# A change to a kernel

A Trainium2 kernel in raw Bass. Each change is traced through the code before it is run; then its result is given, and at the end why.

## The inputs

The reference program's inputs, by name, type and shape:

~~~text
dense_ctx: float32 [2048, 16]
ids: int32 [2048, 16]
tbl_0: float32 [1000, 256]
tbl_1: float32 [1000, 256]
tbl_2: float32 [1250, 256]
tbl_3: float32 [12500, 256]
tbl_4: float32 [1000, 256]
tbl_5: float32 [1250, 256]
tbl_6: float32 [1250, 256]
tbl_7: float32 [1000, 256]
tbl_8: float32 [1000, 256]
tbl_9: float32 [12500, 256]
tbl_10: float32 [1000, 256]
tbl_11: float32 [1000, 256]
tbl_12: float32 [12500, 256]
tbl_13: float32 [12500, 256]
tbl_14: float32 [12500, 256]
tbl_15: float32 [1000, 256]
W_top1: float32 [64, 512]
b_top1: float32 [512]
W_top2: float32 [512, 256]
b_top2: float32 [256]
W_top3: float32 [256, 1]
L0_rec_Ws: float32 [3, 16, 256]
L0_rec_bs: float32 [3, 16]
~~~

## The kernel

This version passes the check below. Lines that stand in the diff are not repeated here, as marked.

~~~python
# ... lines 1 to 7 stand in the diff
NB = B // P
NC = E // P
FB = 4
NK = F // FB
COLS = F * P
BANK = FB * P
PIECE = FB * BANK
# ... lines 15 to 33 stand in the diff
def turn(t, k, c):
    return NK * NC * t + NC * block_order(t).index(k) + c + 1
def pair(t, f, g, c):
    return NP * t + PAIRS.index((f, g, c)) + 1
# ... lines 38 to 61 stand in the diff
    ctx = ExitStack()
    with ctx:
        def sb(name, shape, dt=f32):
            return ctx.enter_context(nc.sbuf_tensor(name, shape, dt))
        def sem(name):
            return ctx.enter_context(nc.semaphore(name))
        gathered = sb("gathered", [P, 2, F, E])
        xt = sb("xt", [P, 2, NC, COLS])
        squares = sb("squares", [P, NC, COLS])
# ... lines 71 to 91 stand in the diff
        bt2 = sb("bt2", [P, 2])
        h1 = sb("h1", [P, 4, WIDE])
# ... lines 94 to 107 stand in the diff
        pair_done = sem("pair_done")
        first_inner_ready = sem("first_inner_ready")
        inner_ready = sem("inner_ready")
        inner_done = sem("inner_done")
        squares_ready = sem("squares_ready")
# ... lines 113 to 139 stand in the diff
            return ap.rearrange("p (f b) -> p f b", f=FB).unsqueeze(2).to_broadcast([P, FB, FB, P])
        def over_f(ap):
            return ap.rearrange("p (g b) -> p g b", g=FB).unsqueeze(1).to_broadcast([P, FB, FB, P])
        def piece(ap):
            return ap.rearrange("p (f g b) -> p f g b", f=FB, g=FB)
        def inner_product(engine, t, d, k0):
            x = xt[:, t % 2, :, :].rearrange("p c (k n) -> p c k n", k=NK)[:, :, k0:, :]
            n = P * (FB - d)
            into = inner[:, :, k0:, min(d, 2) - 1, :]
            into = into[:, :, :, 2 * P:3 * P] if d == 3 else into[:, :, :, 0:n]
            return engine.tensor_tensor(into, x[:, :, :, 0:n], x[:, :, :, P * d:P * d + n], ALU.mult)
        @block.gpsimd
        def _(pool):
            pool.wait_ge(idx_loaded, 16)
            def gather(t):
                for k in block_order(t):
                    if t >= 2:
                        pool.wait_ge(block_done, turn(t - 2, k, NC - 1))
                    for f in range(FB * k, FB * (k + 1)):
                        pool.indirect_dma_start(
                            out=gathered[:, t % 2, f, :], out_offset=None, in_=tables[f],
                            in_offset=bass.IndirectOffsetOnAxis(ap=idx[:, F * t + f:F * t + f + 1].bitcast(u32),
                                                                axis=0),
                        ).then_inc(rows_loaded[t % 2][k], 16)
            def inner_products(t):
                pool.wait_ge(xt_ready, NK * NC * (t + 1))
                pool.wait_ge(inner_done, t)
                for d in range(1, FB):
                    inner_product(nc.gpsimd, t, d, 0).then_inc(inner_ready, 1)
            for t in range(3):
                gather(t)
            for t in range(1, NB):
                inner_products(t)
                if t + 2 < NB:
                    gather(t + 2)
        @block.sync
        def _(sp):
# ... lines 177 to 210 stand in the diff
                f, g, c = PAIRS[n]
                dve.wait_ge(xt_ready, max(turn(t, f, c), turn(t, g, c)))
                if NP * t + n >= RING:
                    dve.wait_ge(pair_done, NP * t + n - RING + 1)
                nc.vector.tensor_tensor(piece(prods[:, (NP * t + n) % RING, :]), over_f(x_bank(g, c)[:, :]),
# ... lines 216 to 242 stand in the diff
            def evacuate(t, k, c):
                act.wait_ge(block_done, turn(t, k, c))
                if t >= 2 and k == 0 and c == 0:
                    act.wait_ge(pair_ready, NP * (t - 1))
                    act.wait_ge(inner_ready, (FB - 1) * (t - 2))
                if t >= 1 and k == 0 and c == 0:
                    act.wait_ge(u_done, t)
                nc.scalar.activation(columns(t, k, c), x_bank(k, c)[:, :], ACT.Copy).then_inc(xt_ready, 1)
            def square(t):
                if t:
                    act.wait_ge(squares_done, t)
                for c in range(NC):
                    nc.scalar.activation(squares[:, c, :], xt[:, t % 2, c, :], ACT.Square).then_inc(squares_ready, 1)
            def clip(t, group):
                n = clipped(t, group) - 1
                if group == "squares":
                    act.wait_ge(squares_done, t + 1)
                elif group == "inner":
                    act.wait_ge(inner_done, t + 1)
                else:
                    act.wait_ge(pair_done, NP * t + 4 * ("ABC".index(group) + 1))
                if n >= RELUS:
                    act.wait_ge(added, n - RELUS + 1)
                width = {"squares": 2 * P, "inner": 3 * P}.get(group, BANK)
                bank = ps_misc if group in ("squares", "inner") else ps_pairs
                once = group == "squares"
# ... lines 269 to 300 stand in the diff
                    done = nc.scalar.activation(y[0:1, 0:width], bank[0:1, 0:width], ACT.Copy)
                done.then_inc(top_ready, 1)
# ... lines 303 to 359 stand in the diff
        def _(pe):
            pe.wait_ge(ident_loaded, 16)
            def transposes(t, k, c):
                r = t % 2
                pe.wait_ge(rows_loaded[r][k], 16 * FB * (t // 2 + 1))
                if k == 2:
                    pe.wait_ge(xt_ready, turn(t, 0, c))
                elif k == 3:
                    pe.wait_ge(pair_ready, pair(t, 0, 1, c))
                elif t:
                    pe.wait_ge(pair_ready, pair(t - 1, k + 1, k + 2, c))
                for i in range(FB):
                    last = nc.tensor.transpose(x_bank(k, c)[:, P * i:P * (i + 1)],
                                               gathered[:, r, FB * k + i, P * c:P * (c + 1)], ident[:])
                last.then_inc(block_done, 1)
            def misc_free(t, what):
                if what == "u":
                    if t:
                        pe.wait_ge(clip_ready, clipped(t - 1, "inner"))
                elif what == "squares":
                    pe.wait_ge(u_ready, t + 1)
                else:
                    pe.wait_ge(clip_ready, clipped(t, "squares"))
            def contract(t, n):
                part, group = n // 2 % 2, n // 4
                c = n % NC
                pe.wait_ge(pair_ready, NP * t + n + 1)
                if n % 4 == 0 and (t or group):
                    pe.wait_ge(clip_ready, clipped(t, "ABC"[group - 1]) if group else clipped(t - 1, "C"))
                for q in range(FB):
                    last = nc.tensor.matmul(ps_pairs[ROWS * q:ROWS * (q + 1), :], w0_sb[:, part, c, :],
                                            prods[:, (NP * t + n) % RING, BANK * q:BANK * (q + 1)],
                                            start=(part == c == 0), stop=(part == 1 and c == NC - 1))
                last.then_inc(pair_done, 1)
            def contract_squares(t):
                misc_free(t, "squares")
                for c in range(NC):
                    pe.wait_ge(squares_ready, NC * t + c + 1)
                    for part in range(2):
                        for q in range(FB):
                            f = FB * q + 2 * part
                            last = nc.tensor.matmul(ps_misc[ROWS * q:ROWS * (q + 1), 0:2 * P], w0_sb[:, part, c, :],
                                                    squares[:, c, P * f:P * (f + 2)],
                                                    start=(part == c == 0), stop=(part == 1 and c == NC - 1))
                last.then_inc(squares_done, 1)
# ... lines 405 to 411 stand in the diff
                else:
                    pe.wait_ge(first_inner_ready, FB - 1)
                for part in range(2):
                    for c in range(NC):
                        for q in range(FB):
                            last = nc.tensor.matmul(ps_misc[ROWS * q:ROWS * (q + 1), 0:3 * P], w0_sb[:, part, c, :],
                                                    inner[:, c, q, part, :],
                                                    start=(part == c == 0), stop=(part == 1 and c == NC - 1))
                last.then_inc(inner_done, 1)
# ... lines 421 to 589 stand in the diff
    import numpy as np
    import concourse.bacc as bacc
    from concourse import mybir as mb
    from concourse.bass_utils import run_bass_kernel_spmd
    f4 = np.float32
    get = lambda n: np.asarray(inputs[n])
    Ws, bs = get("L0_rec_Ws"), get("L0_rec_bs")
    wt = Ws.reshape(L, O, NC, P).transpose(3, 2, 0, 1)
# ... lines 598 to 634 stand in the diff
        "b_top2": np.ascontiguousarray(get("b_top2").reshape(2, P).T),
    }
    nc = bacc.Bacc("TRN2", target_bir_lowering=False, num_devices=1)
    aps = [nc.dram_tensor(f"in_{n}", a.shape, mb.dt.from_np(a.dtype), kind="ExternalInput").ap()
           for n, a in arrays.items()]
    out = nc.dram_tensor("out_y", (NB, P), mb.dt.float32, kind="ExternalOutput").ap()
    tower(nc, aps[:F], *aps[F:], out)
    r = run_bass_kernel_spmd(nc, [{f"in_{n}": a for n, a in arrays.items()}], core_ids=[0])
    return np.asarray(r.results[0]["out_y"]).reshape(B, 1)
~~~

## The check

Each version is built for the chip and then run in the instruction-level simulator with its race detector on. The run must end, and the outputs must be finite and agree with the reference within bounds. A version can fail by a data race, a semaphore race, a deadlock, NaN or inf, wrong values, a read of memory that it has not written, or a refusal by the build. The simulator fills memory that was never written with NaN and refuses most reads of bytes that still belong to an earlier tile.

## Change 1, to the kernel above

~~~diff
--- before.py
+++ after.py
@@ -1,7 +1,6 @@
 import concourse.bass as bass
 from concourse import mybir
 from contextlib import ExitStack
-from itertools import chain
 B, F, E, L, O = 2048, 16, 256, 3, 16
 DENSE, H1, H2 = 16, 512, 256
 P = 128
@@ -15,19 +14,20 @@
 ROWS = 2 * O
 FF = F * F
 LAST = NB - 1
-STEPS = NB + 1
 PAIRS = [(f, g, c) for f, g in ((0, 1), (0, 2), (1, 2), (0, 3), (1, 3), (2, 3)) for c in range(NC)]
 NP = len(PAIRS)
-RING = 4
-ZRING = 2
-NZ = NK
+RING = 5
+ZRING = 3
+HALF = O // 2
+NZ = 4
+LAYER_AFTER = (2, 3, 8, 10)
+NIN = L * O + DENSE
 GROUPS = ["A", "squares", "B", "inner", "C"]
 NG = len(GROUPS)
 RELUS = 2
-CHUNKS = [(0, 4), (4, 4), (8, 4), (12, 2), (14, 1), (15, 1)]
+CHUNKS = [(0, 4), (4, 4), (8, 4), (12, 2), (14, 2)]
 NCHUNK = len(CHUNKS)
-NJOBS = 7
-SHARE = 3
+NJOBS = 8
 WIDE = 4 * P
 def block_order(t):
     return (0, 1, 2, 3) if t == 0 else (0, 2, 1, 3)
@@ -38,24 +38,13 @@
 def clipped(t, group):
     return NG * t + GROUPS.index(group) + 1
 def top_jobs(t):
-    size = [1] * 4 + [4] * 2 + [2]
     jobs = []
-    for n, (first, tiles) in enumerate(CHUNKS):
-        start = first + tiles + 2
-        if tiles == 4:
-            jobs += [(n, j, size[j]) for j in range(NJOBS) if t == min(NB, start + max(0, j - 3))]
-        elif t == start and t < STEPS + 1:
-            jobs += [(n, j, size[j]) for j in range(NJOBS)]
+    for n, (first, tiles) in enumerate(CHUNKS[:-1]):
+        start = first + tiles + 1 if n < NCHUNK - 2 else NB
+        jobs += [(n, j) for j in range(NJOBS) if t == min(NB, start + max(0, j - 4))]
     return jobs
-def moves(s):
-    z0 = [(0, O, s)] if s < NB else []
-    z1 = [(ROWS * q + O, O, s - 1) for q in range(1, FB)] if 1 <= s <= NB else []
-    z2 = [(ROWS * q, O, s - 2) for q in range(1, FB)] if 2 <= s <= NB else []
-    return z0 + z1 + z2
-def moved(s):
-    return 16 * sum(len(moves(i)) for i in range(s + 1))
-def tower(nc, tables, ids, dense, w0, wu, bias0, bias12, identity, pick0, pick12, select, w_top1, w_top2, w_top3,
-          b_top1, b_top2, out):
+def tower(nc, tables, ids, dense, w0, wu, bias0, bias12, identity, pick0, w_top1, w_top2, w_top3, b_top1, b_top2,
+          out):
     f32, i32, u32 = mybir.dt.float32, mybir.dt.int32, mybir.dt.uint32
     ALU = mybir.AluOpType
     ACT = mybir.ActivationFunctionType
@@ -71,21 +60,19 @@
         prods = sb("prods", [P, RING, PIECE])
         inner = sb("inner", [P, NC, NK, 2, 3 * P])
         relus = sb("relus", [P, RELUS, BANK])
-        u_sb = sb("u_sb", [P, 2, BANK])
+        u_sb = sb("u_sb", [P, 2, L - 1, O, F])
         zprods = sb("zprods", [P, ZRING, PIECE])
-        zs = sb("zs", [P, 2, P])
-        ztop = sb("ztop", [P, NB, P])
+        zt = sb("zt", [P, NB, NIN])
+        ztop = sb("ztop", [NIN, WIDE])
         idx = sb("idx", [P, NB * F], i32)
         w0_sb = sb("w0_sb", [P, 2, NC, ROWS])
-        wu_sb = sb("wu_sb", [P, 2, NC, ROWS])
+        wu_sb = sb("wu_sb", [P, NC, ROWS])
         bias0_sb = sb("bias0_sb", [P, 1])
         bias0x2 = sb("bias0x2", [P, 1])
-        bias12_sb = sb("bias12_sb", [P, 1])
+        bias12_sb = sb("bias12_sb", [P, 2 * O])
         ident = sb("ident", [P, P])
-        pick0_sb = sb("pick0_sb", [P, ROWS])
-        pick12_sb = sb("pick12_sb", [P, ROWS])
-        select_sb = sb("select_sb", [P, F, P])
-        wt1 = sb("wt1", [P, 2, H1])
+        pick0_sb = sb("pick0_sb", [P, O])
+        wt1 = sb("wt1", [NIN, H1])
         wt2 = sb("wt2", [P, 4, H2])
         wt3 = sb("wt3", [P, 2, ROWS])
         bt1 = sb("bt1", [P, 4])
@@ -94,14 +81,13 @@
         h2 = sb("h2", [P, 2, WIDE])
         y = sb("y", [1, WIDE])
         ps = [ctx.enter_context(nc.psum_tensor(f"ps{i}", [P, BANK], f32)) for i in range(8)]
-        ps_x, ps_pairs, ps_misc, ps_z, ps_sum = ps[0:4], ps[4], ps[5], ps[6], ps[7]
+        ps_x, ps_pairs, ps_misc, ps_z = ps[0:4], ps[4], ps[5], ps[6:8]
         idx_loaded = sem("idx_loaded")
         ident_loaded = sem("ident_loaded")
         consts_loaded = sem("consts_loaded")
         top_loaded = sem("top_loaded")
         rows_loaded = [[sem(f"rows_loaded{r}{k}") for k in range(NK)] for r in range(2)]
         bias_ready = sem("bias_ready")
-        sum_cleared = sem("sum_cleared")
         block_done = sem("block_done")
         xt_ready = sem("xt_ready")
         pair_ready = sem("pair_ready")
@@ -113,27 +99,21 @@
         squares_done = sem("squares_done")
         clip_ready = sem("clip_ready")
         added = sem("added")
-        zs_ready = sem("zs_ready")
         u_done = sem("u_done")
         u_ready = sem("u_ready")
-        cleared = sem("cleared")
         dense_loaded = sem("dense_loaded")
-        z_moved = sem("z_moved")
-        z_done = sem("z_done")
         zprods_ready = sem("zprods_ready")
-        zclip_ready = sem("zclip_ready")
-        zadded = sem("zadded")
+        zsummed = sem("zsummed")
+        z1_ready = sem("z1_ready")
         top_done = sem("top_done")
         top_ready = sem("top_ready")
         stored = sem("stored")
         block = ctx.enter_context(nc.Block())
-        NCONST, NTOP = 7, 5
+        NCONST, NTOP = 5, 5
         def x_bank(k, c):
             return ps_x[c if k % 2 == 0 else NC + c]
-        def z_bank(s, i):
-            return ps_z if i == 0 or s < NB - 1 else ps_x[i - 1]
         def top_bank(n, j):
-            return (ps_misc, ps_pairs, *ps_x, ps_z)[j] if n == NCHUNK - 1 else ps_misc
+            return (ps_misc, *ps_x, ps_misc, ps_pairs, ps_misc)[j] if n >= NCHUNK - 2 else ps_misc
         def columns(t, k, c):
             return xt[:, t % 2, c, BANK * k:BANK * (k + 1)]
         def over_g(ap):
@@ -177,34 +157,22 @@
             sp.dma_start(idx[:], ids).then_inc(idx_loaded, 16)
             sp.dma_start(ident[:], identity).then_inc(ident_loaded, 16)
             for dst, src in ((w0_sb[:], w0), (wu_sb[:], wu), (bias0_sb[:], bias0), (bias12_sb[:], bias12),
-                             (pick0_sb[:], pick0), (pick12_sb[:], pick12), (select_sb[:], select)):
+                             (pick0_sb[:], pick0)):
                 sp.dma_start(dst, src).then_inc(consts_loaded, 16)
-            sp.wait_ge(cleared, 1)
-            sp.dma_start(ztop[O:ROWS, :, :], dense).then_inc(dense_loaded, 16)
+            sp.dma_start(zt[:, :, L * O:NIN], dense).then_inc(dense_loaded, 16)
             for dst, src in ((wt1[:], w_top1), (wt2[:], w_top2), (wt3[:], w_top3), (bt1[:], b_top1),
                              (bt2[:], b_top2)):
                 sp.dma_start(dst, src).then_inc(top_loaded, 16)
-            def move_z(s):
-                sp.wait_ge(zs_ready, s + 1)
-                for row, rows, t in moves(s):
-                    sp.dma_start(ztop[row:row + rows, t, :], zs[row:row + rows, s % 2, :]).then_inc(z_moved, 16)
             def store(n):
                 first, tiles = CHUNKS[n]
                 sp.wait_ge(top_ready, NJOBS * (n + 1))
                 sp.dma_start(out[first:first + tiles, :].rearrange("a p -> (a p)").unsqueeze(0),
                              y[:, 0:P * tiles]).then_inc(stored, 16)
-            for t in range(NB + 2):
-                if t:
-                    move_z(t - 1)
-                for n, j, _ in top_jobs(t):
-                    if j == NJOBS - 1:
-                        store(n)
-            store(NCHUNK - 1)
+            for n in range(NCHUNK):
+                store(n)
             sp.wait_ge(stored, 16 * NCHUNK)
         @block.vector
         def _(dve):
-            nc.vector.memset(ps_sum[:, 0:P], 0.0).then_inc(sum_cleared, 1)
-            nc.vector.memset(ztop[:, LAST, :], 0.0).then_inc(cleared, 1)
             dve.wait_ge(consts_loaded, 16 * NCONST)
             nc.vector.tensor_tensor(bias0x2[:], bias0_sb[:], bias0_sb[:], ALU.add).then_inc(bias_ready, 1)
             def product(t, n):
@@ -216,27 +184,31 @@
                                         over_g(columns(t, f, c)), ALU.mult).then_inc(pair_ready, 1)
             def layer_product(s, i):
                 n = NZ * s + i
-                dve.wait_ge(u_ready, s + 1)
-                dve.wait_ge(z_done, n + 1)
+                layer, half = i // 2, i % 2
+                if layer == 0:
+                    dve.wait_ge(u_ready, s + 1)
+                    dve.wait_ge(added, NG * (s + 1))
+                else:
+                    dve.wait_ge(z1_ready, s + 1)
                 if n >= ZRING:
-                    dve.wait_ge(zadded, n - ZRING + 1)
-                nc.vector.tensor_tensor(piece(zprods[:, n % ZRING, :]), over_f(z_bank(s, i)[:, :]),
-                                        over_g(u_sb[:, s % 2, :]), ALU.mult).then_inc(zprods_ready, 1)
+                    dve.wait_ge(zsummed, n - ZRING + 1)
+                z = ps_z[s % 2][:, O * layer:O * (layer + 1)]
+                u = u_sb[:, s % 2, layer, HALF * half:HALF * (half + 1), :]
+                into = zprods[:, n % ZRING, :].rearrange("p (o g f) -> p o g f", o=HALF, g=F)
+                nc.vector.tensor_tensor(into, z.unsqueeze(1).unsqueeze(3).to_broadcast([P, HALF, F, F]),
+                                        u.unsqueeze(2).to_broadcast([P, HALF, F, F]),
+                                        ALU.mult).then_inc(zprods_ready, 1)
             for t in range(NB):
-                for i in range(NZ):
-                    product(t, 2 * i)
-                    product(t, 2 * i + 1)
-                    if t:
-                        layer_product(t - 1, i)
-                if t == 0:
-                    dve.wait_ge(xt_ready, NK * NC)
-                    for d in range(1, FB):
-                        inner_product(nc.vector, 0, d, 0).then_inc(first_inner_ready, 1)
-                for n in range(2 * NZ, NP):
+                for n in range(NP):
+                    if t == 0 and n == 2 * NZ:
+                        dve.wait_ge(xt_ready, NK * NC)
+                        for d in range(1, FB):
+                            inner_product(nc.vector, 0, d, 0).then_inc(first_inner_ready, 1)
                     product(t, n)
-            for s in (NB - 1, NB):
-                for i in range(NZ):
-                    layer_product(s, i)
+                    if t and n in LAYER_AFTER:
+                        layer_product(t - 1, LAYER_AFTER.index(n))
+            for i in range(NZ):
+                layer_product(LAST, i)
         @block.scalar
         def _(act):
             act.wait_ge(bias_ready, 1)
@@ -269,32 +241,37 @@
                 nc.scalar.activation(relus[:, n % RELUS, 0:width], bank[:, 0:width], ACT.Relu,
                                      bias=(bias0_sb if once else bias0x2)[:, 0:1],
                                      scale=1.0 if once else 2.0).then_inc(clip_ready, 1)
-            def keep_sums(s):
-                act.wait_ge(sum_cleared, 1)
-                act.wait_ge(added, NG * min(s + 1, NB))
-                if s:
-                    act.wait_ge(zadded, NZ * s)
-                if s >= 2:
-                    act.wait_ge(z_moved, moved(s - 1))
-                nc.scalar.activation(zs[:, s % 2, :], ps_sum[:, 0:P], ACT.Copy).then_inc(zs_ready, 1)
             def keep_u(s):
                 act.wait_ge(u_done, s + 1)
                 if s >= 2:
                     act.wait_ge(zprods_ready, NZ * (s - 1))
-                nc.scalar.activation(u_sb[:, s % 2, :], ps_misc[:, :], ACT.Copy).then_inc(u_ready, 1)
-            def layer_clip(s, i):
+                nc.scalar.activation(u_sb[:, s % 2, :, :, :], ps_misc[:, :].rearrange("p (f l o) -> p l o f", f=F, l=2),
+                                     ACT.Copy).then_inc(u_ready, 1)
+            def layer_sum(s, i):
                 n = NZ * s + i
+                layer, half = i // 2, i % 2
                 act.wait_ge(zprods_ready, n + 1)
-                z = zprods[:, n % ZRING, :]
-                nc.scalar.activation(z, z, ACT.Relu, bias=bias12_sb[:, 0:1]).then_inc(zclip_ready, 1)
+                for m in range(HALF):
+                    o = O * layer + HALF * half + m
+                    z = zprods[:, n % ZRING, FF * m:FF * (m + 1)]
+                    last = nc.scalar.activation(z, z, ACT.Relu, bias=bias12_sb[:, o:o + 1],
+                                                accum_out=zt[:, s, O + o:O + o + 1])
+                last.then_inc(zsummed, 1)
+            def keep_z(s):
+                act.wait_ge(zsummed, NZ * s + 2)
+                nc.scalar.activation(ps_z[s % 2][:, O:2 * O], zt[:, s, O:2 * O], ACT.Copy)
+                nc.scalar.activation(zt[:, s, 0:O], ps_z[s % 2][:, 0:O], ACT.Copy).then_inc(z1_ready, 1)
             def top(n, j):
                 act.wait_ge(top_done, NJOBS * n + j + 1)
                 bank, width = top_bank(n, j), P * CHUNKS[n][1]
-                if j < 4:
-                    done = nc.scalar.activation(h1[:, j, 0:width], bank[:, 0:width], ACT.Relu, bias=bt1[:, j:j + 1])
-                elif j < 6:
-                    done = nc.scalar.activation(h2[:, j - 4, 0:width], bank[:, 0:width], ACT.Relu,
-                                                bias=bt2[:, j - 4:j - 3])
+                if j == 0:
+                    done = nc.scalar.activation(ztop[:, 0:width], bank[0:NIN, 0:width], ACT.Copy)
+                elif j < 5:
+                    done = nc.scalar.activation(h1[:, j - 1, 0:width], bank[:, 0:width], ACT.Relu,
+                                                bias=bt1[:, j - 1:j])
+                elif j < 7:
+                    done = nc.scalar.activation(h2[:, j - 5, 0:width], bank[:, 0:width], ACT.Relu,
+                                                bias=bt2[:, j - 5:j - 4])
                 else:
                     if n:
                         act.wait_ge(stored, 16 * n)
@@ -303,57 +280,49 @@
             for k in range(3):
                 for c in range(NC):
                     evacuate(0, k, c)
-            for t in range(NB + 2):
-                steady, steps = t < NB, t >= 1
-                if 1 <= t <= NB:
+            for t in range(NB):
+                steps, more, jobs = t >= 1, t + 1 < NB, top_jobs(t)
+                if steps:
+                    evacuate(t, 1, 1)
                     clip(t - 1, "C")
-                if 1 <= t < NB:
-                    evacuate(t, 1, 1)
-                if steps:
-                    keep_sums(t - 1)
-                if t == NB:
-                    keep_u(t)
-                if t >= NB:
-                    for i in range(NZ):
-                        layer_clip(t - 1, i)
-                        for n, j, _ in top_jobs(t)[SHARE * i:SHARE * (i + 1)]:
-                            top(n, j)
-                    continue
                 evacuate(t, 3, 0)
                 evacuate(t, 3, 1)
-                if steps:
-                    layer_clip(t - 1, 0)
+                if t >= 2:
+                    layer_sum(t - 2, 3)
                 keep_u(t)
                 square(t)
+                if steps:
+                    layer_sum(t - 1, 0)
                 clip(t, "A")
                 if steps:
-                    layer_clip(t - 1, 1)
+                    layer_sum(t - 1, 1)
+                    keep_z(t - 1)
                 clip(t, "squares")
-                jobs = top_jobs(t)
-                first_layer = len(jobs) == 4
                 if jobs:
                     act.wait_ge(top_loaded, 16 * NTOP)
-                if first_layer:
-                    top(*jobs[0][:2])
-                    top(*jobs[1][:2])
-                if t + 1 < NB:
+                for n, j in jobs[:3]:
+                    top(n, j)
+                if more:
                     for k in (0, 2):
                         for c in range(NC):
                             evacuate(t + 1, k, c)
-                if steps:
-                    layer_clip(t - 1, 2)
-                if first_layer:
-                    top(*jobs[2][:2])
-                    top(*jobs[3][:2])
-                elif jobs:
-                    top(*jobs[0][:2])
+                for n, j in jobs[3:]:
+                    top(n, j)
                 clip(t, "B")
                 if steps:
-                    layer_clip(t - 1, 3)
+                    layer_sum(t - 1, 2)
                 clip(t, "inner")
-                if t + 1 < NB:
+                if more:
                     evacuate(t + 1, 1, 0)
-            keep_sums(NB + 1)
+            clip(LAST, "C")
+            layer_sum(LAST - 1, 3)
+            for n, j in top_jobs(NB):
+                top(n, j)
+            layer_sum(LAST, 0)
+            layer_sum(LAST, 1)
+            keep_z(LAST)
+            layer_sum(LAST, 2)
+            layer_sum(LAST, 3)
             for j in range(NJOBS):
                 top(NCHUNK - 1, j)
         @block.tensor
@@ -405,7 +374,7 @@
             def contract_inner(t):
                 misc_free(t, "inner")
                 if top_jobs(t):
-                    n, j, _ = top_jobs(t)[-1]
+                    n, j = top_jobs(t)[-1]
                     pe.wait_ge(top_ready, NJOBS * n + j + 1)
                 if t:
                     pe.wait_ge(inner_ready, (FB - 1) * t)
@@ -421,169 +390,105 @@
             def add_sums(t, group):
                 n = clipped(t, group) - 1
                 pe.wait_ge(clip_ready, n + 1)
-                if group == "A" and t:
-                    pe.wait_ge(zs_ready, t)
+                if group == "A" and t >= 2:
+                    pe.wait_ge(zprods_ready, NZ * (t - 1))
                 count = {"squares": 2, "inner": 3}.get(group, FB)
                 for i in range(count):
-                    last = nc.tensor.matmul(ps_sum[0:ROWS, 0:P], pick0_sb[:], relus[:, n % RELUS, P * i:P * (i + 1)],
+                    last = nc.tensor.matmul(ps_z[t % 2][:, 0:O], relus[:, n % RELUS, P * i:P * (i + 1)], pick0_sb[:],
                                             start=(group == "A" and i == 0), stop=(group == "C" and i == count - 1))
-                    if i == count - 1:
-                        last.then_inc(added, 1)
-                    yield
-            def repeat_z(s, i):
-                if i == 0:
-                    pe.wait_ge(zs_ready, s + 1)
-                if NZ * s + i:
-                    pe.wait_ge(zprods_ready, NZ * s + (i if s < NB - 1 else 0))
-                if s == NB - 1 and i:
-                    pe.wait_ge(pair_ready, NP * NB)
-                for g in range(FB):
-                    last = nc.tensor.matmul(z_bank(s, i)[:, P * g:P * (g + 1)], select_sb[:, FB * i + g, :],
-                                            zs[:, s % 2, :], start=(g == 0), stop=(g == FB - 1),
-                                            skip_group_check=True)
-                last.then_inc(z_done, 1)
-            def add_layer(s, i, *sums):
-                n = NZ * s + i
-                pe.wait_ge(zclip_ready, n + 1)
-                beside = chain(*sums)
-                for m in range(F):
-                    x = F * i + m
-                    q = 1 + x % 3
-                    last = nc.tensor.matmul(ps_sum[ROWS * q:ROWS * (q + 1), 0:P], pick12_sb[:],
-                                            zprods[:, n % ZRING, P * m:P * (m + 1)],
-                                            start=(x < 3), stop=(x >= FB * F - 3))
-                    if q == 3:
-                        next(beside, None)
-                last.then_inc(zadded, 1)
-                for _ in beside:
-                    pass
+                last.then_inc(added, 1)
             def make_u(s):
                 misc_free(s, "u")
-                if s < NB:
-                    pe.wait_ge(xt_ready, NK * NC * (s + 1))
-                halves = [h for h in range(2) if 0 <= s - h < NB]
-                for h in halves:
+                pe.wait_ge(xt_ready, NK * NC * (s + 1))
+                for f in range(F):
                     for c in range(NC):
-                        for j in range(NK):
-                            last = nc.tensor.matmul(ps_misc[ROWS * j:ROWS * (j + 1), :], wu_sb[:, h, c, :],
-                                                    columns(s - h, j, c), start=(h == halves[0] and c == 0),
-                                                    stop=(h == halves[-1] and c == NC - 1))
+                        last = nc.tensor.matmul(ps_misc[:, ROWS * f:ROWS * (f + 1)],
+                                                xt[:, s % 2, c, P * f:P * (f + 1)], wu_sb[:, c, :],
+                                                start=(c == 0), stop=(c == NC - 1))
                 last.then_inc(u_done, 1)
-            def top(n, j, part=None):
+            def top(n, j, parts=None):
                 first, tiles = CHUNKS[n]
                 bank, width = top_bank(n, j), P * tiles
-                last_chunk = n == NCHUNK - 1
-                if part in (None, 0) and not last_chunk:
-                    if NJOBS * n + j:
+                if parts is None or 0 in parts:
+                    if n < NCHUNK - 2:
+                        if NJOBS * n + j:
+                            pe.wait_ge(top_ready, NJOBS * n + j)
+                        t = first + tiles + 1 + max(0, j - 4)
+                        pe.wait_ge(clip_ready, clipped(t, "squares") if t < NB else clipped(LAST, "inner"))
+                    elif j < 2:
                         pe.wait_ge(top_ready, NJOBS * n + j)
-                    if j == 0:
-                        pe.wait_ge(top_loaded, 16 * NTOP)
-                        pe.wait_ge(dense_loaded, 16)
-                        pe.wait_ge(z_moved, moved(first + tiles + 1))
-                    t = first + tiles + 2 + (max(0, j - 3) if tiles == 4 else 0)
-                    if t < NB:
-                        pe.wait_ge(clip_ready, clipped(t, "squares"))
-                if j < 4:
-                    rows = slice(P * j, P * (j + 1))
-                    done = nc.tensor.matmul(bank[:, 0:width], wt1[:, 0, rows],
-                                            ztop[:, first:first + tiles, :].rearrange("p a b -> p (a b)"),
-                                            start=True, stop=not last_chunk)
-                    if last_chunk:
-                        done = nc.tensor.matmul(bank[:, 0:width], wt1[:, 1, rows], zs[:, (NB + 1) % 2, :],
-                                                start=False, stop=True)
+                        pe.wait_ge(clip_ready, clipped(LAST, "inner"))
+                if j == 0:
+                    pe.wait_ge(zsummed, NZ * (first + tiles))
+                    pe.wait_ge(dense_loaded, 16)
+                    for t in range(tiles):
+                        done = nc.tensor.transpose(bank[0:NIN, P * t:P * (t + 1)], zt[:, first + t, :], ident[:])
                     done.then_inc(top_done, 1)
                     return
-                weights, h, count = (wt2, h1, 4) if j < 6 else (wt3, h2, 2)
-                into = bank[:, 0:width] if j < 6 else bank[0:ROWS, 0:width]
-                for c in range(count) if part is None else [part]:
-                    pe.wait_ge(top_ready, NJOBS * n + (c + 1 if j < 6 else 5 + c))
-                    m = weights[:, c, P * (j - 4):P * (j - 3)] if j < 6 else weights[:, c, :]
+                if j < 5:
+                    pe.wait_ge(top_loaded, 16 * NTOP)
+                    nc.tensor.matmul(bank[:, 0:width], wt1[:, P * (j - 1):P * j], ztop[:, 0:width],
+                                     start=True, stop=True).then_inc(top_done, 1)
+                    return
+                weights, h, count = (wt2, h1, 4) if j < 7 else (wt3, h2, 2)
+                into = bank[:, 0:width] if j < 7 else bank[0:ROWS, 0:width]
+                for c in range(count) if parts is None else parts:
+                    pe.wait_ge(top_ready, NJOBS * n + (c + 2 if j < 7 else 6 + c))
+                    m = weights[:, c, P * (j - 5):P * (j - 4)] if j < 7 else weights[:, c, :]
                     done = nc.tensor.matmul(into, m, h[:, c, 0:width], start=(c == 0), stop=(c == count - 1))
                     if c == count - 1:
                         done.then_inc(top_done, 1)
             def top_slot(t, slot):
                 jobs = top_jobs(t)
-                if len(jobs) == 4:
-                    top(*jobs[slot][:2])
-                elif jobs:
-                    n, j, count = jobs[0]
-                    if slot < count:
-                        top(n, j, slot)
+                if len(jobs) == 5:
+                    for n, j in (jobs[:2], jobs[2:3], jobs[3:4], jobs[4:])[slot]:
+                        top(n, j)
+                elif jobs and slot < (4 if jobs[0][1] < 7 else 2):
+                    top(*jobs[0], parts=[slot])
             for k in range(3):
                 for c in range(NC):
                     transposes(0, k, c)
             pe.wait_ge(consts_loaded, 16 * NCONST)
-            pe.wait_ge(sum_cleared, 1)
-            for t in range(NB + 2):
-                steps = t >= 1
-                if 1 <= t <= NB:
+            for t in range(NB):
+                steps, more = t >= 1, t + 1 < NB
+                if steps:
+                    transposes(t, 1, 1)
                     contract(t - 1, NP - 1)
-                if 1 <= t < NB:
-                    transposes(t, 1, 1)
-                if 1 <= t <= NB:
-                    for _ in add_sums(t - 1, "C"):
-                        pass
-                if steps:
-                    repeat_z(t - 1, 0)
-                if t == NB:
-                    make_u(t)
-                if t >= NB:
-                    for i in range(1, NZ):
-                        repeat_z(t - 1, i)
-                    for i in range(NZ):
-                        add_layer(t - 1, i)
-                        for n, j, _ in top_jobs(t)[SHARE * i:SHARE * (i + 1)]:
-                            top(n, j)
-                    continue
+                    add_sums(t - 1, "C")
                 for c in range(NC):
+                    contract(t, c)
                     transposes(t, 3, c)
-                    contract(t, c)
                 make_u(t)
-                if steps:
-                    repeat_z(t - 1, 1)
-                    add_layer(t - 1, 0)
                 contract(t, 2)
                 contract(t, 3)
                 contract_squares(t)
-                if steps:
-                    add_layer(t - 1, 1, add_sums(t, "A"))
-                    repeat_z(t - 1, 2)
-                else:
-                    for _ in add_sums(t, "A"):
-                        pass
+                add_sums(t, "A")
                 top_slot(t, 0)
                 contract(t, 4)
                 top_slot(t, 1)
-                if t + 1 < NB:
+                if more:
                     transposes(t + 1, 0, 0)
                 contract(t, 5)
-                if t + 1 < NB:
+                if more:
                     for k, c in ((0, 1), (2, 0), (2, 1)):
                         transposes(t + 1, k, c)
                 top_slot(t, 2)
-                if steps:
-                    add_layer(t - 1, 2, add_sums(t, "squares"))
-                    repeat_z(t - 1, 3)
-                else:
-                    for _ in add_sums(t, "squares"):
-                        pass
+                add_sums(t, "squares")
                 top_slot(t, 3)
                 contract(t, 6)
                 contract(t, 7)
                 contract_inner(t)
-                if steps:
-                    add_layer(t - 1, 3, add_sums(t, "B"))
-                else:
-                    for _ in add_sums(t, "B"):
-                        pass
+                add_sums(t, "B")
                 contract(t, 8)
-                for _ in add_sums(t, "inner"):
-                    pass
+                add_sums(t, "inner")
                 contract(t, 9)
                 contract(t, 10)
-                if t + 1 < NB:
+                if more:
                     transposes(t + 1, 1, 0)
-            pe.wait_ge(zs_ready, STEPS + 1)
+            contract(LAST, NP - 1)
+            add_sums(LAST, "C")
+            for n, j in top_jobs(NB):
+                top(n, j)
             for j in range(NJOBS):
                 top(NCHUNK - 1, j)
 def kernel(**inputs):
@@ -598,37 +503,20 @@
     o = np.arange(O)
     w0 = np.zeros((P, 2, NC, ROWS), f4)
     w0[:, 0, :, :O] = w0[:, 1, :, O:] = wt[:, :, 0]
-    wu = np.zeros((P, 2, NC, ROWS), f4)
-    wu[:, 0, :, :O] = wt[:, :, 1]
-    wu[:, 1, :, O:] = wt[:, :, 2]
-    pick0 = np.zeros((FB, 2, O, ROWS), f4)
-    pick0[:, :, o, o] = 1
-    pick12 = np.zeros((FB, 2, O, ROWS), f4)
-    pick12[:, 0, o, O + o] = 1
-    pick12[:, 1, o, o] = 1
-    select = np.zeros((FB, 2, O, F, FB, 2, O), f4)
-    for g in range(F):
-        select[0, 0, g, g, :, 0, :] = 1
-        select[1:, 1, g, g, :, 1, :] = 1
-    w1 = get("W_top1")
-    w_top1 = np.zeros((FB, 2, O, 2, H1), f4)
-    w_top1[0, 0, :, 0], w_top1[0, 1, :, 0] = w1[:O], w1[L * O:]
-    w_top1[1:, 1, :, 0] = w1[O:2 * O]
-    w_top1[1:, 0, :, 0] = w_top1[1:, 0, :, 1] = w1[2 * O:3 * O]
+    wu = np.ascontiguousarray(wt[:, :, 1:]).reshape(P, NC, ROWS)
+    pick0 = np.ascontiguousarray(np.broadcast_to(np.eye(O, dtype=f4), (P // O, O, O))).reshape(P, O)
     w_top3 = np.zeros((P, 2, ROWS), f4)
     w_top3[:, :, 0] = get("W_top3").reshape(2, P).T
     arrays = {f"tbl_{f}": get(f"tbl_{f}") for f in range(F)} | {
         "ids": np.ascontiguousarray(get("ids").reshape(NB, P, F).transpose(1, 0, 2)).reshape(P, NB * F),
-        "dense": np.ascontiguousarray(get("dense_ctx").T).reshape(DENSE, NB, P),
+        "dense": np.ascontiguousarray(get("dense_ctx").reshape(NB, P, DENSE).transpose(1, 0, 2)),
         "w0": w0,
         "wu": wu,
         "bias0": np.ascontiguousarray(np.broadcast_to(bs[0], (P // O, O))).reshape(P, 1),
-        "bias12": np.ascontiguousarray(np.broadcast_to(bs[1:].reshape(1, 2 * O), (FB, 2 * O))).reshape(P, 1),
+        "bias12": np.ascontiguousarray(np.broadcast_to(bs[1:].reshape(1, 2 * O), (P, 2 * O))),
         "identity": np.eye(P, dtype=f4),
-        "pick0": pick0.reshape(P, ROWS),
-        "pick12": pick12.reshape(P, ROWS),
-        "select": select.reshape(P, F, P),
-        "w_top1": w_top1.reshape(P, 2, H1),
+        "pick0": pick0,
+        "w_top1": get("W_top1"),
         "w_top2": np.ascontiguousarray(get("W_top2").reshape(4, P, H2).transpose(1, 0, 2)),
         "w_top3": w_top3,
         "b_top1": np.ascontiguousarray(get("b_top1").reshape(4, P).T),
~~~

### Trace

1. The diff, hunk by hunk.
 - Constants: `RING` 4→5, `ZRING` 2→3, `NZ = 4`, new `HALF`, `LAYER_AFTER`, `NIN = 64`, five `CHUNKS`, `NJOBS = 8`. `chain`, `STEPS` and `SHARE` go.
 - `top_jobs` is rewritten and now yields pairs; `moves` and `moved` go.
 - Buffers: `u_sb` is reshaped, `zt` is new, `ztop`, `wt1`, `wu_sb`, `pick0_sb` and `bias12_sb` are reshaped, and `zs`, `select_sb` and `pick12_sb` go. `ps_z` becomes ps[6:8].
 - Semaphores: `zsummed` and `z1_ready` are new; `zs_ready`, `z_moved`, `z_done`, `zclip_ready`, `zadded`, `cleared` and `sum_cleared` go.
 - SP: five constants, dense into `zt`, stores only.
 - DVE: `layer_product` is batch-major and follows products 2, 3, 8 and 10.
 - ACT: `layer_sum` with `accum_out`, `keep_z`, a new `top`, a new step order.
 - PE: `add_sums` into `ps_z`, new `make_u`, new `top`, `top_slot` and step order.
 - Host: arrays are reshaped to match.

2. Does SBUF still hold everything? Bytes per partition: gathered 32768, xt 32768, squares 16384, prods 40960, inner 24576, relus 4096, u_sb 4096, zprods 24576, zt 4096, ztop 2048, idx 1024, w0 512, wu 256, the three biases 136, ident 512, pick0 64, wt1 2048, wt2 4096, wt3 256, bt1 and bt2 24, h1 8192, h2 4096, y 2048. The sum is 209632. The Trainium skill's SBUF page gives about 208 KiB usable, so about 3200 bytes remain; padding of the few small tensors takes well under that.

3. Is the arithmetic of the layers kept? `make_u` writes ps_misc columns 32f + (l,o) with batch on partitions, and `wu` is `wt[:, :, 1:]` in (l,o) order. `keep_u` turns "(f l o)" into "l o f", 16·2·16 = 512. In `layer_product`, z is indexed by g, u by (o,f), and the output is (o,g,f), 8·16·16 = 2048 = PIECE. `layer_sum` sums 256 values into `zt` column O+o. Columns run z0, z1, z2, dense, and `W_top1` is passed unpermuted; the old split of `w1` had that same order. The values agree. The tensor_tensor has one PSUM input and one SBUF input, which is legal.

4. Are the `has_written` bits safe? In `make_u` each f runs c=0 with start, then c=1, before the next f, so a later start clears only finished columns. In `ps_z[t%2]` the only start is group A, i=0, and every other matmul of the tile accumulates on columns 0:16. `keep_z` writes columns 16:32 by ACT, which no matmul adds to.

5. Can engines meet in a `ps_z` bank? `add_sums(t,"A")` waits for `zprods_ready` 4(t-1), so the DVE reads of tile t-2 are over, and `layer_product(t-2,2)` had waited for `z1_ready`, so ACT is out too. `keep_z(s)` waits for `zsummed` 4s+2, hence both layer-0 products have been read. `layer_product(s,0)` waits for `added` 5(s+1), hence PE has finished the tile. The bank is guarded.

6. The rings. `layer_product(t-1,2)` waits for `zsummed` 4(t-1), met by `layer_sum(t-2,3)` early in ACT step t. `layer_product(t-1,3)` needs 4(t-1)+1, met by `layer_sum(t-1,0)`. Product n with RING 5 waits for `pair_done` four behind. No cycle shows here.

7. The swapped beginning of a step: PE does `transposes(t,1,1)`, `contract(t-1,11)`, `add_sums(t-1,"C")`; ACT does `evacuate(t,1,1)`, then `clip(t-1,"C")`. The transpose waits for all products of t-1, and product 11 needs `pair_done` 12(t-1)+7, already issued in step t-1. Both sides move on.

8. `top_jobs` by hand. For t<5 it is empty. At t=5 it is (0,0)…(0,4), at t=6 [(0,5)], at t=7 [(0,6)], at t=8 [(0,7)], and chunk 1 repeats this from t=9. At t=16 it is (2,7) and all of chunk 3.

9. Step t=5. ACT runs `for n, j in jobs[:3]` (j 0, 1, 2) before the evacuations of tile 6. PE issues j 0 and 1 in slot 0 and j 2 in slot 1, both ahead of `transposes(6,0,0)`. ACT takes j 3 and 4 after the evacuations, and PE issues them in slots 2 and 3. The orders agree.

10. Step t=6: does the single job also agree? `jobs[:3]` is [(0,5)], so ACT, after `clip(6,"squares")`, runs `top(0,5)`, whose first line is `act.wait_ge(top_done, NJOBS * n + j + 1)`, that is, 6. Chunk 0's jobs 0 to 4 have given 5. On PE, `top_slot(6, slot)` calls `top(*jobs[0], parts=[slot])` for slots 0 to 3, and `done.then_inc(top_done, 1)` fires only at `c == count - 1`, c=3, in slot 3.

11. What stands between slot 0 and slot 3 on PE? `contract(6,4)`, slot 1, `transposes(7,0,0)`, `contract(6,5)`, then the loop over (0,1), (2,0), (2,1), then slot 2 and `add_sums(6,"squares")`. `transposes(7,2,0)` takes the branch `if k == 2: pe.wait_ge(xt_ready, turn(t, 0, c))`, and turn(7,0,0) = 8·7+0+0+1 = 57. `xt_ready` is incremented only in `evacuate`, once per block. By then ACT has evacuated seven whole tiles, 56. The 57th is `evacuate(7,0,0)`, which in the ACT program stands in `if more:` after `for n, j in jobs[:3]: top(n, j)`.

12. So PE waits at 57 for an ACT instruction behind `top(0,5)`, and ACT waits at `top_done` 6 for a PE matmul behind `transposes(7,2,0)`. Could either pass another way? Each engine has its own instruction stream and nothing lifts its wait; no other engine increments either semaphore. The cycle is closed on every schedule. The removed code served a single job, `elif jobs: top(*jobs[0][:2])`, after the evacuations.

13. Is anything earlier fatal? Steps 0 to 4 have no jobs. `dense` goes into `zt` columns 48:64, disjoint from ACT's columns, and `dense_loaded` guards the transpose. `ztop`, h1 and h2 are rewritten only after later `top_done` counts. `accum_out` is taken as overwriting; the Trainium skill does not say whether it could add to old bytes. The tail banks of chunk 3 are ps_misc, ps_x and ps_pairs; ps_x and ps_pairs are free after `contract(LAST, 11)` and the clip of C, ps_misc once ACT has also done `top(2,7)`; this is never reached.

14. Weighing: the operands look legal and SBUF fits, and no race shows up to step 5. The PE–ACT cycle in step t=6 is certain. The forecast is that the run stops there with both engines waiting, and DVE, Pool and SP behind them.

Verdict before the run: it deadlocks (chance of passing: 3 in 100).

### Result

The version deadlocked.

~~~text
DeadlockException: Deadlock detected!
simulate(): machine quiescent with 15 timeline(s) still parked — deadlock:
  Core 0: ACT waits for PE, PE waits for ACT.
  Core 0: ACT is stuck at I-2271 (Activation, kernel.py:273): top_done (Sem130) is 5 and must be >= 6. PE I-4555 (Matmult, kernel.py:438) would add 1, but comes 12 instructions after I-4539, where PE is stuck; 34 more instructions would add to it.
  Core 0: PE is stuck at I-4539 (Matmult, kernel.py:341): xt_ready (Sem114) is 56 and must be >= 57. ACT I-2276 (Activation, kernel.py:222) would add 1, but comes 3 instructions after I-2271, where ACT is stuck; 71 more instructions would add to it.
  Core 0: PL is stuck at I-544 (EventSemaphore, just before kernel.py:130): xt_ready (Sem114) is 56 and must be >= 64. ACT I-2276 (Activation, kernel.py:222) would add 1, but comes 3 instructions after I-2271, where ACT is stuck; 71 more 
~~~

## Trying a fix

Steps 10 to 12 found this. ACT at `top_done` 5 of 6 is `top(0,5)`; PE at `xt_ready` 56 of 57 is `transposes(7,2,0)`. `jobs[:3]` places a single job before the evacuations. The repair places it after them; the five-job split already matches PE.

~~~diff
--- before.py
+++ after.py
@@ -301,5 +301,6 @@
                 if jobs:
                     act.wait_ge(top_loaded, 16 * NTOP)
-                for n, j in jobs[:3]:
+                early = 3 if len(jobs) == 5 else 0
+                for n, j in jobs[:early]:
                     top(n, j)
                 if more:
@@ -307,5 +308,5 @@
                         for c in range(NC):
                             evacuate(t + 1, k, c)
-                for n, j in jobs[3:]:
+                for n, j in jobs[early:]:
                     top(n, j)
                 clip(t, "B")
~~~

Single jobs now follow `evacuate(t + 1, 2, 1)`, whose transposes PE issues before slot 2, so slot 3 can raise `top_done`. Job 7 finishes in slot 1 and waits harmlessly. `contract_inner` still waits for `top_ready`, and counts and space stay unchanged. The same order serves steps 10 to 12, 14 and 15. The remaining risk is an unseen fault in the tail or in the values, which the deadlock hid. Chance of passing: 86 in 100.

The patched version passed the check.

The pass confirms that moving lone jobs behind ACT's evacuations breaks the wait cycle, and that the tail and the values meet the check; the patched version was not run on a chip. The patch cures the fault. It gives up a lone job's place before four evacuations. Issuing all its parts on PE before `transposes(t + 1, 2, 0)` would be another place to mend, not tried here.

## Why change 1 failed

The deciding rule comes from the code: each engine's stream runs in order, and a wait is met only if the increments it counts do not stand behind that same wait, directly or through waits of other engines. Before the change, the lone job's place after the evacuations kept this order. A chip would hang too (not run): the Trainium skill's page "Debugging Trainium Hangs" lists unsatisfiable semaphore waits as a cause.

The trace in hindsight. The forecast of a deadlock at t=6 was right. Steps 10 to 12 decided it and hold on a recount; the SBUF sum of 209632 bytes in step 2 also recounts. The failing run settles that the build accepted the version and that it got as far as t=6. On step 13's doubt about `accum_out`: the patched version keeps the line and met the value check in the simulator. That DVE and SP stand behind, as step 14 has it, is likely: the printed message names only ACT, PE and Pool.

To carry over. Where one job's matmuls are spread over several slots of the PE program, and a change moves the slots or the wait for the job, find the slot that increments the semaphore and list every PE wait before it. Then check that whatever those waits need from ACT, directly or through another engine, is issued before ACT waits for the job.
